# A change to a kernel

A Trainium2 kernel in raw Bass. Each change is traced through the code before it is run; then its result is given, and at the end why.

## The inputs

From the reference program:

~~~python
kernel_name = 'mk_vit_tower_cls_d1_tok_img768_r4_2c2c1e'
~~~

The reference program's inputs, by name, type and shape:

~~~text
x: float32 [16, 96, 96, 3]
cls_tok: float32 [1, 1, 192]
L0_tok_W: float32 [768, 192]
L0_tok_b: float32 [192]
L0_tok_emb_table: float32 [38, 192]
L0_attn_A_log: float32 [192, 16]
L0_attn_D_param: float32 [192]
L0_attn_W_bc: float32 [192, 32]
L0_attn_W_dt: float32 [192, 48]
L0_attn_W_dtp: float32 [48, 192]
L0_attn_b_dt: float32 [192]
L0_attn_rms_scale: float32 [192]
L0_ffn_ln1_g: float32 [192]
L0_ffn_ln1_b: float32 [192]
L0_ffn_qkv_w: float32 [576, 192]
L0_ffn_proj_w: float32 [192, 192]
L0_ffn_proj_b: float32 [192]
L0_ffn_ln2_g: float32 [192]
L0_ffn_ln2_b: float32 [192]
L0_ffn_gate_w: float32 [8, 192]
L0_ffn_gate_b: float32 [8]
L0_ffn_w1: float32 [8, 768, 192]
L0_ffn_b1: float32 [8, 768]
L0_ffn_w2: float32 [8, 192, 768]
L0_ffn_b2: float32 [8, 192]
~~~

## The kernel

This version passes the check below. Parts that the changes do not touch are left out, as marked.

~~~python
import concourse.bass as bass
from concourse import mybir
from contextlib import ExitStack
import numpy as np
BATCH, IMG, CH, PATCH = 16, 96, 3, 16
GRID = IMG // PATCH
NPATCH = GRID * GRID
DIM = 192
PDIM = PATCH * PATCH * CH
TOK = NPATCH + 2
T = BATCH * TOK
GROUPS = 2
GB = (6, 10)
GT = tuple(b * TOK for b in GB)
GP = tuple(b * NPATCH for b in GB)
TMAX = max(GT)
CK = 2
CW = DIM // CK
KP = PDIM // 128
NST = 16
RANK = 48
CPT = 128 // NST
TILES = DIM // CPT
TPC = CW // CPT
SUB = 32
TPS = SUB // CPT
STACKS = DIM // SUB
PARTS = 3
HEADS, HD = 12, 16
HPC = HEADS // CK
HG = 3
HGN = HEADS // HG
PAIRS = tuple(b // 2 for b in GB)
PAIR0 = (0, PAIRS[0], BATCH // 2)
BATCH0 = (0, GB[0], BATCH)
QROWS = 64
EXP, HIDDEN, TOPK = 8, 768, 2
MT = HIDDEN // 128
NTT = tuple(-(-t // 128) for t in GT)
TT = tuple(tuple(min(128 * i, t - 128) for i in range(n)) for t, n in zip(GT, NTT))
TILE0 = (0, NTT[0], sum(NTT))
SLOTS = 4
BANK = 512
SCAN_LAG = 3
def build(nc, a, out):
    f32, bf16, u32 = mybir.dt.float32, mybir.dt.bfloat16, mybir.dt.uint32
    ALU, ACT, AX = mybir.AluOpType, mybir.ActivationFunctionType, mybir.AxisListType
    ctx = ExitStack()
    with ctx:
        def sb(name, shape, dt=f32):
            return ctx.enter_context(nc.sbuf_tensor(name, list(shape), dt))
        def per_group(name, shape, dt=f32):
            return [sb(f"{name}{g}", [n[g] if isinstance(n, tuple) else n for n in shape], dt)
                    for g in range(GROUPS)]
        sems = {}
        def S(name, g=None):
            key = name if g is None else f"{name}_{g}"
            if key not in sems:
                sems[key] = ctx.enter_context(nc.semaphore(key))
            return sems[key]
# ... lines 61 to 74 left out
        w_proj = sb("w_proj", [CW, CK, DIM])
        w_gate = sb("w_gate", [CW, CK, EXP])
        b_gate = sb("b_gate", [128, EXP])
        w1 = sb("w1", [CW, CK, SLOTS, HIDDEN])
        b1 = sb("b1", [128, EXP * MT])
        w2 = sb("w2", [128, SLOTS, MT, DIM])
        b2 = sb("b2", [EXP, DIM])
# ... lines 82 to 91 left out
        EPS_LN, EPS_RMS, CLAMP, ZERO = range(4)
# ... lines 93 to 102 left out
        qT = per_group("qT", [CW, CK, tuple(t + QROWS - TOK for t in GT)])
        t_q = [q[:, :, 0:t] for q, t in zip(qT, GT)]
        t_u = per_group("t_u", [CW, CK, GT])
# ... lines 106 to 134 left out
        aT, x2, rT, tT = lng, t_u, t_l, delta
# ... lines 136 to 142 left out
        cw = per_group("cw", [128, NTT, EXP])
        cwT = [q[0:EXP].rearrange("p c t -> p (c t)")[:, 0:n * 128].rearrange("p (t n) -> p t n", t=n)
               for q, n in zip(sq, NTT)]
        FA = [ctx.enter_context(nc.psum_tensor(f"FA{g}", [128, 2, BANK], f32)) for g in range(GROUPS)]
        FB = [ctx.enter_context(nc.psum_tensor(f"FB{g}", [128, 2, BANK], f32)) for g in range(GROUPS)]
        A0, B0 = FA[0], FB[0]
        UP, DN = FA[1], FB[1]
        block = ctx.enter_context(nc.Block())
        def bcast(ap, axis, n):
            ap = ap.unsqueeze(axis)
            shape = list(ap.shape)
            shape[axis] = n
            return ap.broadcast_to(shape)
        order = schedule()
        LN_ORDER = [(kind, g) for name, *a_ in order if name == "ln_mean" for kind, g in [a_]]
        def ln_no(kind, g):
            return LN_ORDER.index((kind, g)) + 1
        LN_IN = {0: hT, 1: h1, 3: x2}
        LN_OUT = {0: xn, 1: zz, 3: tT}
        def fb_of(kind, g):
            return FB[g] if kind == 0 else B0
        STACKED = 16 * 2 * PARTS
        LOADS = list(range(EXP)) + list(reversed(range(EXP - SLOTS)))
        def weights_in(x):
            e = expert_at(x)
            last = max(i for i, l in enumerate(LOADS) if l == e and (x >= EXP or i < EXP))
            return 16 * sum(l % SLOTS == e % SLOTS for l in LOADS[:last + 1])
        SIGNALS = {"bc_mm": 2, "bc_rep": 2, "qk_mm": 2 * CK, "q_done": CK, "slots": 3, "sp_abs": CK, "sp_max": CK,
                   "dtp_mm": CK, "emb_mm": CK, "rms_done": CK, "x_in": 2, "n1_rep": CK, "proj_mm": CK, "x2": CK,
                   "parts_g": PARTS, "parts_u": PARTS}
        def nth(name, g, n=1):
            return SIGNALS.get(name, 1) * g + n
        def run(steps):
            for name, *args in order:
                if name in steps:
                    steps[name](*args)
        @block.sync
        def _(sp):
            for k in range(0, KP, KP // 2):
                sp.dma_start(w_tok[:, k:k + KP // 2], a["w_tok"][:, k:k + KP // 2]) \
                    .then_inc(S("emb_in", k // (KP // 2)), 16)
                sp.dma_start(patches[:, k:k + KP // 2, 0:GP[0]], a["patches"][:, k:k + KP // 2, 0:GP[0]]) \
                    .then_inc(S("emb_in", k // (KP // 2)), 16)
            sp.dma_start(patches[:, :, GP[0]:], a["patches"][:, :, GP[0]:]).then_inc(S("patches_in", 1), 16)
            for dst, name in ((c_rep, "c_rep"), (c_sum, "c_sum")):
                sp.dma_start(dst[:], a[name]).then_inc(S("scan_const_in"), 16)
            for dst, name in ((w_qkv, "w_qkv"), (w_proj, "w_proj"), (w_gate, "w_gate"), (b_gate, "b_gate"),
                              (b1, "b1"), (b2, "b2"), (c_head, "c_head"), (c_hblk, "c_hblk"), (c_eye, "c_eye"),
                              (c_iota, "c_iota")):
                sp.dma_start(dst[:], a[name]).then_inc(S("attn_w_in"), 16)
            def load_expert(e):
                sp.dma_start(w1[:, :, e % SLOTS, :], a["w1"][:, :, e, :]).then_inc(S("w1_in", e % SLOTS), 16)
                sp.dma_start(w2[:, e % SLOTS], a["w2"][:, e]).then_inc(S("w2_in", e % SLOTS), 16)
            def stack(g):
                for k, what in ((0, 0), (1, 0), (0, 1), (1, 1), (2, 0), (2, 1)):
                    ready, src, dst = (("parts_g", part_g, stk_g), ("parts_u", part_u, stk_u))[what]
                    for p in range(PARTS):
                        if k == 0:
                            sp.wait_ge(S(ready), nth(ready, g, p + 1))
                        sp.dma_start(
                            dst[g][SUB * p:SUB * (p + 1), k:STACKS:CW // SUB, :],
                            src[g][SUB * k:SUB * (k + 1), :, p, :]).then_inc(S(f"stacked{k}", g), 16)
            stack(0)
            for e in range(SLOTS):
                load_expert(e)
            stack(1)
            for e in range(SLOTS, EXP):
                sp.wait_ge(S("down_mm"), downs_before(e - SLOTS + 1))
                load_expert(e)
            for e in reversed(range(EXP - SLOTS)):
                sp.wait_ge(S("down_mm"), downs_before(2 * EXP - SLOTS - e))
                load_expert(e)
            for g in range(GROUPS):
                sp.wait_ge(S("acc_done", g), EXP * NTT[g] + 1)
                for t, lo in enumerate(TT[g]):
                    skip = 128 * t - lo
                    row = sum(GT[:g]) + lo
                    sp.dma_start(out[row + skip:row + 128, :], acc[g][skip:128, t, :]) \
                        .then_inc(S("stored"), 16)
            sp.wait_ge(S("stored"), 16 * sum(NTT))
        CONST_IN, SCAN_W_IN, SCAN_CONST_IN, ATTN_W_IN = 16 * 5, 16 * 3, 16 * 2, 16 * 10
        @block.gpsimd
        def _(pool):
            for g in range(GROUPS):
                pool.memset(qT[g][:, :, GT[g]:], 0.0).then_inc(S("q_pad"), 1)
            def scan(g, j):
                if not 2 <= j < TILES + 2:
                    return
                n = TILES * g + j - 2
                pool.wait_ge(S("scanned"), n + 1)
                if n >= 3:
                    pool.wait_ge(S("summed"), n - 2)
                if j == 2:
                    pool.wait_ge(S("bc_rep"), nth("bc_rep", g, 2))
                nc.gpsimd.tensor_tensor(prod[:, n % 3, 0:GT[g]], hst[:, n % 3, 0:GT[g]], c_repl[g][:], ALU.mult) \
                    .then_inc(S("product"), 1)
            run({"scan": scan})
        @block.scalar
        def _(act):
            A = nc.scalar.activation
            tables = [None]
            def use(which):
                if tables[0] != which:
                    act.add_instruction(mybir.InstLoadActFuncSet(
                        name=nc.get_next_instruction_name(), engine=mybir.EngineType.Activation,
                        act_func_set_id=which, ins=[], outs=[]))
                    tables[0] = which
            for dst, name in ((cols, "cols"), (pos, "pos"), (c_mean, "c_mean"), (c_bias, "c_bias"),
                              (a_log, "a_log")):
                act.dma_start(dst[:], a[name]).then_inc(S("const_in"), 16)
            for dst, name in ((w_dt, "w_dt"), (w_bc, "w_bc"), (w_dtp, "w_dtp")):
                act.dma_start(dst[:], a[name]).then_inc(S("scan_w_in"), 16)
            use(LN_EXP)
            act.wait_ge(S("const_in"), CONST_IN)
            def ln_mean(kind, g):
                act.wait_ge(S("ln_centred"), ln_no(kind, g))
                A(sq[g][:], cen[g][:], ACT.Square).then_inc(S("ln_squared"), 1)
            def ln_var(kind, g):
                n = ln_no(kind, g)
                use(LN_EXP)
                act.wait_ge(S("ln_var"), n)
                A(rs[g][:], fb_of(kind, g)[0:CW, 1, 0:GT[g]], ACT.Ln, bias=c_bias[0:CW, EPS_LN:EPS_LN + 1]) \
                    .then_inc(S("ln_log"), 1)
                act.wait_ge(S("ln_log"), n)
                A(rs[g][:], rs[g][:], ACT.Exp, scale=-0.5).then_inc(S("ln_rstd"), 1)
            def ln1(g):
                use(LN_EXP)
                act.wait_ge(S("ln1_var"), nth("ln1_var", g, 1))
                A(rs2[g], rs2[g], ACT.Ln, bias=c_bias[0:CW, EPS_LN:EPS_LN + 1]).then_inc(S("ln1_log"), 1)
                act.wait_ge(S("ln1_log"), nth("ln1_log", g, 1))
                A(rs2[g], rs2[g], ACT.Exp, scale=-0.5).then_inc(S("ln1_rstd"), 1)
            def bc(g):
                act.wait_ge(S("dt_mm"), nth("dt_mm", g, 1))
                A(dtr[g][:], FB[g][0:RANK, 0, 0:GT[g]], ACT.Copy).then_inc(S("dt_low"), 1)
                act.wait_ge(S("bc_mm"), nth("bc_mm", g, 1))
                A(b_rep[g][:], FA[g][:, 0, 0:GT[g]], ACT.Copy, scale=0.25).then_inc(S("bc_rep"), 1)
                act.wait_ge(S("bc_mm"), nth("bc_mm", g, 2))
                A(c_repl[g][:], FA[g][:, 1, 0:GT[g]], ACT.Copy).then_inc(S("bc_rep"), 1)
            def dtp(g):
                use(LN_EXP)
                for c in range(CK):
                    act.wait_ge(S("dtp_mm"), nth("dtp_mm", g, c + 1))
                    A(t_abs[g][:, c], FB[g][0:CW, c, 0:GT[g]], ACT.Abs, bias=cols[:, c, B_DT:B_DT + 1]) \
                        .then_inc(S("sp_abs"), 1)
                act.wait_ge(S("sp_abs"), nth("sp_abs", g, 2))
                A(t_q[g], t_abs[g][:], ACT.Exp, scale=-1.0).then_inc(S("sp_exp"), 1)
            def softplus(g):
                use(LN_EXP)
                act.wait_ge(S("sp_plus1"), nth("sp_plus1", g, 1))
                A(t_l[g][:], t_u[g][:], ACT.Ln).then_inc(S("sp_ln"), 1)
                act.wait_ge(S("sp_ln"), nth("sp_ln", g, 1))
                A(t_abs[g][:], t_l[g][:], ACT.Exp, scale=-1.0).then_inc(S("sp_inv"), 1)
            def rms(g):
                act.wait_ge(S("sp_done"), nth("sp_done", g, 1))
                A(sq[g][:], delta[g][:], ACT.Square).then_inc(S("rms_sq"), 1)
            def rms_norm(g):
                use(LN_EXP)
                act.wait_ge(S("rms_mm"), nth("rms_mm", g, 1))
                A(rs[g][:], FA[g][0:CW, 0, 0:GT[g]], ACT.Ln, bias=c_bias[0:CW, EPS_RMS:EPS_RMS + 1]) \
                    .then_inc(S("rms_log"), 1)
                act.wait_ge(S("rms_log"), nth("rms_log", g, 1))
                A(rs[g][:], rs[g][:], ACT.Exp, scale=-0.5).then_inc(S("rms_rstd"), 1)
            def clamp(g):
                use(GELU_TANH)
                act.wait_ge(S("rms_done"), nth("rms_done", g, 2))
                A(t_u[g][:], t_q[g], ACT.Tanh, scale=1.0 / HALF,
                  bias=c_bias[0:CW, CLAMP:CLAMP + 1]).then_inc(S("clamp_tanh"), 1)
            def logs(g):
                use(LN_EXP)
                act.wait_ge(S("clamped"), nth("clamped", g, 1))
                A(lng[g][:], delta[g][:], ACT.Ln).then_inc(S("ln_g"), 1)
                act.wait_ge(S("ln_g"), nth("ln_g", g, 1))
                A(t_l[g][:], lng[g][:], ACT.Exp, scale=0.5).then_inc(S("sqrt_g"), 1)
            def scan(g, j):
                if j >= TILES:
                    return
                use(GELU_TANH)
                n = TILES * g + j
                if n == 0:
                    act.wait_ge(S("abias"), 1)
                act.wait_ge(S("spread"), n + 1)
                if n >= 3:
                    act.wait_ge(S("scanned"), n - 2)
                A(abar[:, n % 3, 0:GT[g]], FA[g][:, n % 2, 0:GT[g]], ACT.Tanh, scale=-0.5, bias=abias[:, j:j + 1]) \
                    .then_inc(S("abar"), 1)
            def qk(g):
# ... lines 329 to 336 left out
                for h in range(HPC):
                    A(kM[:, 1, h, 0:GT[g]], B0[0:CW, 1, 0:GT[g]], ACT.Copy, scale=c_head[:, h:h + 1]) \
                        .then_inc(S("k_done"), 1)
            def exps(g):
                use(LN_EXP)
                for p in range(PAIRS[g]):
                    n = PAIR0[g] + p
                    act.wait_ge(S("shifted"), n + 1)
                    A(pr[g][:, p], pr[g][:, p], ACT.Exp, scale=HD ** -0.5).then_inc(S("probs"), 1)
            def probs_t(g, p):
                n = PAIR0[g] + p
                act.wait_ge(S("probs_T"), n + 1)
                if n >= 2:
                    act.wait_ge(S("pv"), n - 1)
                A(prT[:, n % 2], A0[0:HG * TOK, 0, :], ACT.Copy).then_inc(S("probsT_done"), 1)
            def out_t(g, p):
                n = PAIR0[g] + p
                act.wait_ge(S("out_T"), n + 1)
                for c in range(CK):
                    A(aT[g][:, c, 2 * p * TOK:2 * (p + 1) * TOK].rearrange("p (b t) -> p b t", b=2),
                      B0[0:CW, n % 2, 128 * c:128 * c + 128].rearrange("p (b t) -> p b t", b=2)[:, :, 0:TOK],
                      ACT.Copy).then_inc(S("attn_out"), 1)
            def gate_top(g):
                use(GELU_TANH)
                act.wait_ge(S("gate_diff"), nth("gate_diff", g, 1))
                A(gs[:, 1, 0:NTT[g]], gs[:, 0, 0:NTT[g]], ACT.Tanh, scale=0.5).then_inc(S("gate_tanh"), 1)
            def up(x, m):
                n = x * MT + m
                use(GELU_TANH)
                if n == 0:
                    for k in range(CW // SUB):
                        for h in range(GROUPS):
                            act.wait_ge(S(f"stacked{k}", h), STACKED)
                act.wait_ge(S("up_mm"), n + 1)
                if x >= 2 and m == 0:
                    act.wait_ge(S("down_mm"), downs_before(x - 1))
                e = expert_at(x)
                g = x // EXP
                A(act_h[:, x % 2, m, 0:GT[g]], UP[:, n % 2, 0:GT[g]], ACT.Gelu, bias=b1[:, MT * e + m:MT * e + m + 1]) \
                    .then_inc(S("hidden"), 1)
            run({"ln_mean": ln_mean, "ln_var": ln_var, "ln1": ln1, "bc": bc, "dtp": dtp, "softplus": softplus,
                 "rms": rms, "rms_norm": rms_norm, "clamp": clamp, "logs": logs, "scan": scan, "qk": qk,
                 "exps": exps, "probs_t": probs_t, "out_t": out_t, "gate_top": gate_top, "up": up})
        @block.vector
        def _(dve):
            V = nc.vector
            TTE, STT, TS = V.tensor_tensor, V.scalar_tensor_tensor, V.tensor_scalar
            count = [0]
            def chain(ins):
                count[0] += 1
                ins.then_inc(S("dve_chain"), 1)
                dve.wait_ge(S("dve_chain"), count[0])
# ... lines 389 to 393 left out
            def affine(y, scale, shift):
                for c in range(CK):
                    last = TS(y[:, c], y[:, c], cols[:, c, scale:scale + 1], cols[:, c, shift:shift + 1],
                              ALU.mult, ALU.add)
                return last
            def ln_mean(kind, g):
                x = LN_IN[kind][g]
                if kind == 1:
                    dve.wait_ge(S("scan_out"), CK * (g + 1))
                TTE(sq[g][:, 0], x[:, 0], x[:, 1], ALU.add).then_inc(S("ln_presum"), 1)
                dve.wait_ge(S("ln_mean"), ln_no(kind, g))
                TTE(cen[g][:], x[:], bcast(fb_of(kind, g)[0:CW, 0, 0:GT[g]], 1, CK), ALU.subtract) \
                    .then_inc(S("ln_centred"), 1)
            def ln_var(kind, g):
                y = LN_OUT[kind][g]
                dve.wait_ge(S("ln_squared"), ln_no(kind, g))
                TTE(sq[g][:, 0], sq[g][:, 0], sq[g][:, 1], ALU.add).then_inc(S("ln_sqsum"), 1)
                dve.wait_ge(S("ln_rstd"), ln_no(kind, g))
                last = TTE(y[:], cen[g][:], bcast(rs[g][:], 1, CK), ALU.mult)
# ... lines 413 to 419 left out
            def ln1(g):
                dve.wait_ge(S("ln_out"), ln_no(1, g))
                dve.wait_ge(S("ln1_rstd"), nth("ln1_rstd", g, 1))
                chain(TTE(n1[g][:], zz[g][:], bcast(rs2[g], 1, CK), ALU.mult))
                affine(n1[g], LN1_G, LN1_B).then_inc(S("n1_done"), 1)
            def embed(g):
                hv = hT[g][:].rearrange("p c (b t) -> p c b t", t=TOK)
                pe_v = FA[g][0:CW, :, 0:GP[g]].rearrange("p c (b t) -> p c b t", t=NPATCH)
                V.tensor_copy(hv[:, :, :, 0], bcast(cols[:, :, CLS], 2, GB[g])).then_inc(S("slots"), 1)
                V.tensor_copy(hv[:, :, :, 1], bcast(pos[:, :, 0], 2, GB[g])).then_inc(S("slots"), 1)
                dve.wait_ge(S("emb_mm"), nth("emb_mm", g, 2))
                TTE(hv[:, :, :, 2:], pe_v, bcast(posb[:], 2, GB[g]), ALU.add).then_inc(S("slots"), 1)
                dve.wait_ge(S("slots"), nth("slots", g, 3))
            def bc(g):
                dve.wait_ge(S("ln_out"), ln_no(0, g))
                uv = uin[g][:].rearrange("p c (b t) -> p (c b) t", t=TOK)
                xv = xn[g][:].rearrange("p c (b t) -> p (c b) t", t=TOK)
                TTE(uv[:, :, 1:], xv[:, :, 1:], xv[:, :, :-1], ALU.add).then_inc(S("x_in"), 1)
                V.tensor_copy(uv[:, :, 0:1], xv[:, :, 0:1]).then_inc(S("x_in"), 1)
            def dtp(g):
                for c in range(CK):
                    dve.wait_ge(S("sp_abs"), nth("sp_abs", g, c + 1))
                    TS(t_max[g][:, c], FB[g][0:CW, c, 0:GT[g]], cols[:, c, B_DT:B_DT + 1], 0.0, ALU.add, ALU.max) \
                        .then_inc(S("sp_max"), 1)
                dve.wait_ge(S("sp_exp"), nth("sp_exp", g, 1))
                TS(t_u[g][:], t_q[g], 1.0, None, ALU.add).then_inc(S("sp_plus1"), 1)
                dve.wait_ge(S("sp_plus1"), nth("sp_plus1", g, 1))
                STT(out=t_q[g], in0=t_u[g][:], scalar=1.0, in1=t_q[g], op0=ALU.subtract,
                    op1=ALU.subtract).then_inc(S("sp_low"), 1)
            def softplus(g):
                dve.wait_ge(S("sp_max"), nth("sp_max", g, 2))
                dve.wait_ge(S("sp_ln"), nth("sp_ln", g, 1))
                chain(TTE(t_max[g][:], t_max[g][:], t_l[g][:], ALU.add))
                dve.wait_ge(S("sp_inv"), nth("sp_inv", g, 1))
                dve.wait_ge(S("sp_low"), nth("sp_low", g, 1))
                chain(TTE(t_q[g], t_q[g], t_abs[g][:], ALU.mult))
                TTE(delta[g][:], t_max[g][:], t_q[g], ALU.subtract).then_inc(S("sp_done"), 1)
            def rms(g):
                dve.wait_ge(S("rms_sq"), nth("rms_sq", g, 1))
                TTE(sq[g][:, 0], sq[g][:, 0], sq[g][:, 1], ALU.add).then_inc(S("rms_sqsum"), 1)
            def rms_norm(g):
                dve.wait_ge(S("sp_done"), nth("sp_done", g, 1))
                dve.wait_ge(S("rms_rstd"), nth("rms_rstd", g, 1))
                for c in range(CK):
                    STT(out=t_q[g][:, c], in0=delta[g][:, c], scalar=cols[:, c, RMS_S:RMS_S + 1],
                        in1=rs[g][:], op0=ALU.mult, op1=ALU.mult).then_inc(S("rms_done"), 1)
            def clamp(g):
                dve.wait_ge(S("clamp_tanh"), nth("clamp_tanh", g, 1))
                TS(delta[g][:], t_u[g][:], HALF, CENTER, ALU.mult, ALU.add).then_inc(S("clamped"), 1)
            def split(src, parts, g, done):
                V.tensor_copy(parts[:, :, 0], src[:]).then_inc(S(done), 1)
                dve.wait_ge(S(done), nth(done, g, 1))
                chain(TTE(cen[g][:], src[:], parts[:, :, 0], ALU.subtract))
                V.tensor_copy(parts[:, :, 1], cen[g][:]).then_inc(S(done), 1)
                dve.wait_ge(S(done), nth(done, g, 2))
                TTE(parts[:, :, 2], cen[g][:], parts[:, :, 1], ALU.subtract).then_inc(S(done), 1)
                dve.wait_ge(S(done), nth(done, g, 3))
# ... lines 477 to 486 left out
            def scan(g, j):
                n = TILES * g + j
                if j == TPC + SCAN_LAG:
                    scan_output(g, 0)
                if j < TILES:
                    dve.wait_ge(S("spread"), n + 1)
                    if j == 0:
                        dve.wait_ge(S("bc_rep"), nth("bc_rep", g, 2))
                    if n >= 3:
                        dve.wait_ge(S("scanned"), n - 2)
                    TTE(bx[:, n % 3, 0:GT[g]], FB[g][:, 0, 0:GT[g]], b_rep[g][:], ALU.mult).then_inc(S("bx_w"), 1)
                if 1 <= j <= TILES:
                    m = n - 1
                    dve.wait_ge(S("bx_w"), m + 1)
                    dve.wait_ge(S("abar"), m + 1)
                    STT(out=bx[:, m % 3, 0:GT[g]], in0=abar[:, m % 3, 0:GT[g]], scalar=1.0, in1=bx[:, m % 3, 0:GT[g]],
                        op0=ALU.add, op1=ALU.mult).then_inc(S("bx"), 1)
                if 2 <= j <= TILES + 1:
                    m = n - 2
                    dve.wait_ge(S("reset"), m + 1)
                    if m >= 3:
                        dve.wait_ge(S("product"), m - 2)
                    V.tensor_tensor_scan(hst[:, m % 3, 0:GT[g]], abar[:, m % 3, 0:GT[g]], bx[:, m % 3, 0:GT[g]], 0.0,
                                         ALU.mult, ALU.add).then_inc(S("scanned"), 1)
                if 1 <= j <= TILES:
                    dve.wait_ge(S("bx"), n)
                    V.memset(abar[:, (n - 1) % 3, 0:GT[g]:TOK], 0.0).then_inc(S("reset"), 1)
                if j == TILES + SCAN_LAG - 1:
                    scan_output(g, 1)
            def scan_output(g, c):
                n = TILES * g + TPC * (c + 1)
                dve.wait_ge(S("summed"), n)
                chain(STT(out=h1[g][:, c], in0=xn[g][:, c], scalar=cols[:, c, D_PAR:D_PAR + 1],
                          in1=FB[g][0:CW, 1, 0:GT[g]], op0=ALU.mult, op1=ALU.add))
                TTE(h1[g][:, c], h1[g][:, c], hT[g][:, c], ALU.add).then_inc(S("scan_out"), 1)
# ... lines 522 to 535 left out
            def v(g, b):
                dve.wait_ge(S("v_mm"), BATCH0[g] + b + 1)
                if g >= 1 and b == 0:
                    dve.wait_ge(S("pv"), PAIR0[g])
                TTE(vblk[:, b], A0[0:HG * TOK, b % 2, 0:DIM].rearrange("p (i j) -> p i j", i=HGN),
                    bcast(c_hblk[:], 1, HGN), ALU.mult).then_inc(S("v_done"), 1)
            def scores(g, p):
                n = PAIR0[g] + p
                s = B0[:, n % 2, 0:HEADS * TOK].rearrange("p (h k) -> p h k", h=HEADS)
                dve.wait_ge(S("scores"), n + 1)
                chain(V.reduce_max(mx[:, p], s, AX.X))
                TTE(pr[g][:, p].rearrange("p (h k) -> p h k", h=HEADS), s, bcast(mx[:, p], 2, TOK),
                    ALU.subtract).then_inc(S("shifted"), 1)
            def exps(g):
                for p in range(PAIRS[g]):
                    n = PAIR0[g] + p
                    dve.wait_ge(S("probs"), n + 1)
                    V.reduce_sum(sm[:, p], pr[g][:, p].rearrange("p (h k) -> p h k", h=HEADS), AX.X) \
                        .then_inc(S("prob_sum"), 1)
                dve.wait_ge(S("prob_sum"), PAIR0[g + 1])
                chain(V.reciprocal(rsm[:, 0:PAIRS[g]], sm[:, 0:PAIRS[g]]))
            def pv(g, p):
                n = PAIR0[g] + p
                dve.wait_ge(S("pv"), n + 1)
                if p >= 2:
                    dve.wait_ge(S("out_T"), n - 1)
                TTE(ao[g][:, n % 2].rearrange("p (h d) -> p h d", h=HEADS),
                    A0[:, 1, 0:DIM].rearrange("p (h d) -> p h d", h=HEADS),
                    bcast(rsm[:, p], 2, HD), ALU.mult).then_inc(S("attn_norm"), 1)
            def proj(g):
                for c in range(CK):
                    dve.wait_ge(S("proj_mm"), nth("proj_mm", g, c + 1))
                    STT(out=x2[g][:, c], in0=A0[0:CW, c, 0:GT[g]], scalar=cols[:, c, PROJ_B:PROJ_B + 1],
                        in1=zz[g][:, c], op0=ALU.add, op1=ALU.add).then_inc(S("x2"), 1)
                dve.wait_ge(S("x2"), nth("x2", g, 2))
                TTE(rT[g][:], x2[g][:], h1[g][:], ALU.add).then_inc(S("residual"), 1)
            def gate_top(g):
                dve.wait_ge(S("gate_mm"), nth("gate_mm", g, 1))
                k = NTT[g]
                chain(TTE(lg[:, 0:k], A0[:, 0, 0:k * EXP].rearrange("p (t e) -> p t e", t=k),
                          bcast(b_gate[:], 1, k), ALU.add))
                for t in range(NTT[g]):
                    last = V.max(m8[:, t], lg[:, t])
                chain(last)
                TTE(gs[:, 0, 0:k], m8[:, 0:k, 1], m8[:, 0:k, 0], ALU.subtract).then_inc(S("gate_diff"), 1)
                for t in range(NTT[g]):
                    last = V.max_index(i8[:, t], m8[:, t], lg[:, t])
                chain(last)
                V.tensor_copy(i8f[:, 0:k], i8[:, 0:k]).then_inc(S("gate_idx"), 1)
            def gate_weights(g):
                dve.wait_ge(S("gate_tanh"), nth("gate_tanh", g, 1))
                k = NTT[g]
# ... lines 588 to 593 left out
                chain(last)
                TTE(cw[g][:], cwa[:, 0:k], cwb[:, 0:k], ALU.add).then_inc(S("cw"), 1)
                dve.wait_ge(S("cw_T"), nth("cw_T", g, 1))
                V.tensor_copy(cwT[g], A0[0:EXP, 1, 0:k * 128].rearrange("p (t n) -> p t n", t=k)) \
                    .then_inc(S("cwT_done"), 1)
            def acc_init(g):
                dve.wait_ge(S("acc_mm", g), NTT[g])
                last = V.tensor_copy(acc[g][:, 0:2], A0[:, 0, 0:2 * DIM].rearrange("p (t d) -> p t d", t=2))
                if NTT[g] > 2:
                    last = V.tensor_copy(acc[g][:, 2], A0[:, 1, 0:DIM])
                last.then_inc(S("acc_done", g), 1)
            def down(x, t):
                g, e = x // EXP, expert_at(x)
                n = downs_before(x) + t
                dve.wait_ge(S("down_mm"), n + 1)
                dve.wait_ge(S("acc_done", g), NTT[g] * (x % EXP - 1) + t + 2 if x % EXP else 1)
                STT(out=acc[g][:, t], in0=DN[:, n % 2, 0:DIM], scalar=cw[g][:, t, e:e + 1],
                    in1=acc[g][:, t], op0=ALU.mult, op1=ALU.add).then_inc(S("acc_done", g), 1)
            run({"embed": embed, "ln_mean": ln_mean, "ln_var": ln_var, "ln1": ln1, "bc": bc, "dtp": dtp,
                 "softplus": softplus, "rms": rms, "rms_norm": rms_norm, "clamp": clamp, "logs": logs, "scan": scan,
                 "qk": qk, "v": v, "scores": scores, "exps": exps, "pv": pv, "proj": proj,
                 "gate_top": gate_top, "gate_weights": gate_weights, "acc_init": acc_init, "down": down})
        @block.tensor
        def _(pe):
            MM, TR = nc.tensor.matmul, nc.tensor.transpose
            def both(dst, lhs, rhs, lhs_cols=slice(None)):
                for c in range(CK):
                    last = MM(dst, lhs[:, c, lhs_cols], rhs[:, c], start=(c == 0), stop=(c == CK - 1))
                return last
            def mean_of(dst, sums):
                return MM(dst, c_mean[:], sums[:, 0], start=True, stop=True)
            def embed(g):
                if g:
                    pe.wait_ge(S("patches_in", g), 16)
                for k in range(KP):
                    if g == 0 and k % (KP // 2) == 0:
                        pe.wait_ge(S("emb_in", k // (KP // 2)), 32)
                    for c in range(CK):
                        last = MM(FA[g][0:CW, c, 0:GP[g]], w_tok[:, k, CW * c:CW * (c + 1)],
                                  patches[:, k, sum(GP[:g]):sum(GP[:g + 1])], start=(k == 0), stop=(k == KP - 1))
                        if k == KP - 1:
                            last.then_inc(S("emb_mm"), 1)
            def ln_mean(kind, g):
                if kind == 0:
                    pe.wait_ge(S("const_in"), CONST_IN)
                if kind == 1 and g >= 1:
                    pe.wait_ge(S("acc_done", g - 1), 1)
                pe.wait_ge(S("ln_presum"), ln_no(kind, g))
                mean_of(fb_of(kind, g)[0:CW, 0, 0:GT[g]], sq[g]).then_inc(S("ln_mean"), 1)
            def ln_var(kind, g):
                pe.wait_ge(S("ln_sqsum"), ln_no(kind, g))
                mean_of(fb_of(kind, g)[0:CW, 1, 0:GT[g]], sq[g]).then_inc(S("ln_var"), 1)
            def bc(g):
                pe.wait_ge(S("scan_w_in"), SCAN_W_IN)
                pe.wait_ge(S("ln_out"), ln_no(0, g))
                both(FB[g][0:RANK, 0, 0:GT[g]], w_dt, xn[g]).then_inc(S("dt_mm"), 1)
                for i in range(2):
                    for c in range(CK):
                        last = MM(FA[g][:, i, 0:GT[g]], w_bc[:, c, i], xn[g][:, c],
                                  start=(c == 0), stop=(c == CK - 1))
                    last.then_inc(S("bc_mm"), 1)
            def dtp(g):
                pe.wait_ge(S("dt_low"), nth("dt_low", g, 1))
                for c in range(CK):
                    MM(FB[g][0:CW, c, 0:GT[g]], w_dtp[:, CW * c:CW * (c + 1)], dtr[g][:], start=True, stop=True) \
                        .then_inc(S("dtp_mm"), 1)
            def rms(g):
                pe.wait_ge(S("rms_sqsum"), nth("rms_sqsum", g, 1))
                pe.wait_ge(S("bc_rep"), nth("bc_rep", g, 1))
                mean_of(FA[g][0:CW, 0, 0:GT[g]], sq[g]).then_inc(S("rms_mm"), 1)
            def scan(g, j):
                if j < TILES:
                    spread(g, j)
                if SCAN_LAG <= j:
                    state_sum(g, j - SCAN_LAG)
# ... lines 669 to 683 left out
            def state_sum(g, j):
                n = TILES * g + j
                c, jj = j // TPC, j % TPC
                pe.wait_ge(S("product"), n + 1)
                if jj == 0 and c >= 1:
                    pe.wait_ge(S("scan_out"), CK * g + c)
                lo = CW - CPT - CPT * jj
                MM(FB[g][0:CW, 1, 0:GT[g]], c_sum[:, lo:lo + CW], prod[:, n % 3, 0:GT[g]], start=(jj == 0),
                   stop=(jj == TPC - 1)).then_inc(S("summed"), 1)
            def qk(g):
                if g == 0:
                    pe.wait_ge(S("attn_w_in"), ATTN_W_IN)
                pe.wait_ge(S("n1_done"), nth("n1_done", g, 1))
                for bank, base in ((A0, 0), (B0, DIM)):
                    for c in range(CK):
                        both(bank[0:CW, c, 0:GT[g]], w_qkv, n1[g], slice(base + CW * c, base + CW * (c + 1))) \
                            .then_inc(S("qk_mm"), 1)
# ... lines 701 to 748 left out
            def out_t(g, p):
# ... lines 750 to 758 left out
                last.then_inc(S("out_T"), 1)
            def proj(g):
                pe.wait_ge(S("attn_out"), CK * PAIR0[g + 1])
                for c in range(CK):
                    both(A0[0:CW, c, 0:GT[g]], w_proj, aT[g], slice(CW * c, CW * (c + 1))) \
                        .then_inc(S("proj_mm"), 1)
            def gate_top(g):
                pe.wait_ge(S("ln_out"), ln_no(3, g))
                for t, lo in enumerate(TT[g]):
                    for c in range(CK):
                        last = MM(A0[:, 0, EXP * t:EXP * (t + 1)], tT[g][:, c, lo:lo + 128], w_gate[:, c],
                                  start=(c == 0), stop=(c == CK - 1))
                last.then_inc(S("gate_mm"), 1)
            def gate_weights(g):
                pe.wait_ge(S("cw"), nth("cw", g, 1))
                for t in range(NTT[g]):
                    last = TR(A0[0:EXP, 1, 128 * t:128 * (t + 1)], cw[g][:, t], c_eye[:])
                last.then_inc(S("cw_T"), 1)
            def acc_init(g):
                pe.wait_ge(S("cwT_done"), nth("cwT_done", g, 1))
                pe.wait_ge(S("residual"), nth("residual", g, 1))
# ... lines 780 to 785 left out
                    last.then_inc(S("acc_mm", g), 1)
            def up(x, m):
                n = MT * x + m
                e, g = expert_at(x), x // EXP
                if m == 0:
                    pe.wait_ge(S("w1_in", e % SLOTS), weights_in(x))
                if n >= 2:
                    pe.wait_ge(S("hidden"), n - 1)
                else:
                    pe.wait_ge(S("abar"), GROUPS * TILES)
                both(UP[:, n % 2, 0:GT[g]], w1[:, :, e % SLOTS], tT[g], slice(128 * m, 128 * (m + 1))) \
                    .then_inc(S("up_mm"), 1)
            def down(x, t):
                e = expert_at(x)
                if t == 0:
                    pe.wait_ge(S("hidden"), MT * (x + 1))
                    pe.wait_ge(S("w2_in", e % SLOTS), weights_in(x))
                g = x // EXP
                n = downs_before(x) + t
                if n < 2:
                    pe.wait_ge(S("scan_out"), GROUPS * CK)
                else:
                    first = downs_before(EXP)
                    h, before = (0, 0) if n - 2 < first else (1, first)
                    pe.wait_ge(S("acc_done", h), n - 2 - before + 2)
                for m in range(MT):
                    last = MM(DN[:, n % 2, 0:DIM], act_h[:, x % 2, m, TT[g][t]:TT[g][t] + 128],
                              w2[:, e % SLOTS, m], start=(m == 0), stop=(m == MT - 1))
                last.then_inc(S("down_mm"), 1)
            run({"embed": embed, "ln_mean": ln_mean, "ln_var": ln_var, "bc": bc, "dtp": dtp, "rms": rms,
                 "scan": scan, "qk": qk, "v": v, "scores": scores, "probs_t": probs_t, "pv": pv,
                 "out_t": out_t, "proj": proj, "gate_top": gate_top, "gate_weights": gate_weights,
                 "acc_init": acc_init, "up": up, "down": down})
def expert_at(x):
    return x if x < EXP else 2 * EXP - 1 - x
def downs_before(x):
    return NTT[0] * min(x, EXP) + NTT[1] * max(x - EXP, 0)
def schedule():
    def front(g):
        return [(("embed", g), 1), (("ln_mean", 0, g), 2), (("ln_var", 0, g), 3), (("bc", g), 1),
                (("dtp", g), 3), (("softplus", g), 3), (("rms", g), 1), (("rms_norm", g), 2),
                (("clamp", g), 2), (("logs", g), 4)]
    def scan(g):
        return [(("scan", g, j), 1) for j in range(TILES + SCAN_LAG)]
    def attention(g):
        steps = [(("ln_mean", 1, g), 3), (("ln_var", 1, g), 3), (("ln1", g), 3), (("qk", g), 0)]
        for b in range(GB[g]):
            steps.append((("v", g, b), 0))
            if b % 2:
                steps.append((("scores", g, b // 2), 1))
        steps.append((("exps", g), 3))
        n = PAIRS[g]
        for p in range(n + 2):
            if p < n:
                steps.append((("probs_t", g, p), 1))
            if 1 <= p < n + 1:
                steps.append((("pv", g, p - 1), 1))
            if p >= 2:
                steps.append((("out_t", g, p - 2), 1))
        return steps + [(("proj", g), 3), (("ln_mean", 3, g), 3), (("ln_var", 3, g), 4),
                        (("gate_top", g), 3), (("gate_weights", g), 2), (("acc_init", g), 1)]
    def experts(g):
        steps, n = [], NTT[g]
        for e in range(EXP + 1):
            t = 0
            for m in range(MT):
                if e < EXP:
                    steps.append((("up", EXP * g + e, m), UP_US[g]))
                if e >= 1 and (m + 1) * n // MT > t:
                    steps.append((("down", EXP * g + e - 1, t), 1.9))
                    t += 1
        return steps
    def weave(main, filler):
        order, filler, room = [], list(filler), 0
        for step, free in main:
            order.append(step)
            room += free
            while filler and room > 0:
                order.append(filler[0][0])
                room -= filler.pop(0)[1]
        return order + [step for step, _ in filler]
    UP_US = (0.8, 1.3)
    order = [step for step, _ in front(0)]
    order += weave(scan(0), [(step, 2) for step, _ in front(1)])
    order += weave(scan(1), [(step, 1) for step, _ in attention(0)])
    order += weave(attention(1), experts(0))
    return order + [step for step, _ in experts(1)]
LO, HI = 0.0001, 10.0
CENTER, HALF = (HI + LO) / 2.0, (HI - LO) / 2.0
LN_EPS, RMS_EPS = 1e-05, 1e-06
LN_EXP, GELU_TANH = 6, 10
def constants():
# ... lines 878 to 885 left out
    bias = np.tile(np.array([LN_EPS, RMS_EPS, -CENTER / HALF, 0.0], np.float32), (128, 1))
    return {
# ... lines 888 to 893 left out
        "c_iota": np.tile(np.arange(EXP, dtype=np.float32), (128, 1)),
        "c_bias": bias,
    }
def layouts(x, cls_tok, L0_tok_W, L0_tok_b, L0_tok_emb_table, L0_attn_A_log, L0_attn_D_param, L0_attn_W_bc,
# ... lines 898 to 900 left out
    def chunked(w):
        return w.reshape(CK, CW, -1).transpose(1, 0, 2)
# ... lines 903 to 906 left out
    return {
# ... lines 908 to 911 left out
        "w_bc": np.tile(chunked(L0_attn_W_bc).reshape(CW, CK, 2, 1, NST), (CPT, 1)).reshape(CW, CK, 2, 128),
# ... lines 913 to 924 left out
def kernel(**inputs):
# ... lines 926 to 930 left out
    for name, v in data.items():
        v = np.ascontiguousarray(v)
        arrays[f"{name}_dram"] = v
        aps[name] = nc.dram_tensor(f"{name}_dram", v.shape, mybir.dt.from_np(v.dtype), kind="ExternalInput").ap()
    out = nc.dram_tensor("out_dram", (T, DIM), mybir.dt.float32, kind="ExternalOutput").ap()
# ... lines 936 to 939 left out
~~~

## The check

Each version is built for the chip and then run in the instruction-level simulator with its race detector on. The run must end, and the outputs must be finite and agree with the reference within bounds. A version can fail by a data race, a semaphore race, a deadlock, NaN or inf, wrong values, a read of memory that it has not written, or a refusal by the build. The simulator fills memory that was never written with NaN and refuses most reads of bytes that still belong to an earlier tile.

## Change 1, to the kernel above

~~~diff
--- before.py
+++ after.py
@@ -39,16 +39,21 @@
 NTT = tuple(-(-t // 128) for t in GT)
 TT = tuple(tuple(min(128 * i, t - 128) for i in range(n)) for t, n in zip(GT, NTT))
 TILE0 = (0, NTT[0], sum(NTT))
-SLOTS = 4
+SLOTS = 2
+PLACES = GROUPS * EXP
 BANK = 512
 SCAN_LAG = 3
 def build(nc, a, out):
-    f32, bf16, u32 = mybir.dt.float32, mybir.dt.bfloat16, mybir.dt.uint32
+    f32, f32r, bf16, u32 = mybir.dt.float32, mybir.dt.float32r, mybir.dt.bfloat16, mybir.dt.uint32
     ALU, ACT, AX = mybir.AluOpType, mybir.ActivationFunctionType, mybir.AxisListType
     ctx = ExitStack()
     with ctx:
+        place = {}
         def sb(name, shape, dt=f32):
+            place[name] = -(-nc.sbuf_base // 32) * 32
             return ctx.enter_context(nc.sbuf_tensor(name, list(shape), dt))
+        def over(old, name, shape, dt):
+            return nc.alloc_sbuf_tensor_at(name, list(shape), dt, offset=place[old])
         def per_group(name, shape, dt=f32):
             return [sb(f"{name}{g}", [n[g] if isinstance(n, tuple) else n for n in shape], dt)
                     for g in range(GROUPS)]
@@ -75,7 +80,9 @@
         w_proj = sb("w_proj", [CW, CK, DIM])
         w_gate = sb("w_gate", [CW, CK, EXP])
         b_gate = sb("b_gate", [128, EXP])
-        w1 = sb("w1", [CW, CK, SLOTS, HIDDEN])
+        w1_raw = sb("w1_raw", [CW, CK, HIDDEN])
+        w1_hi = sb("w1_hi", [CW, CK, SLOTS, HIDDEN], f32r)
+        w1_lo = sb("w1_lo", [CW, CK, SLOTS, HIDDEN], f32r)
         b1 = sb("b1", [128, EXP * MT])
         w2 = sb("w2", [128, SLOTS, MT, DIM])
         b2 = sb("b2", [EXP, DIM])
@@ -143,6 +150,8 @@
         cw = per_group("cw", [128, NTT, EXP])
         cwT = [q[0:EXP].rearrange("p c t -> p (c t)")[:, 0:n * 128].rearrange("p (t n) -> p t n", t=n)
                for q, n in zip(sq, NTT)]
+        tT_hi = [over(f"t_u{g}", f"tT_hi{g}", [CW, CK, GT[g]], f32r) for g in range(GROUPS)]
+        tT_lo = [over(f"qT{g}", f"tT_lo{g}", [CW, CK, GT[g]], f32r) for g in range(GROUPS)]
         FA = [ctx.enter_context(nc.psum_tensor(f"FA{g}", [128, 2, BANK], f32)) for g in range(GROUPS)]
         FB = [ctx.enter_context(nc.psum_tensor(f"FB{g}", [128, 2, BANK], f32)) for g in range(GROUPS)]
         A0, B0 = FA[0], FB[0]
@@ -162,11 +171,6 @@
         def fb_of(kind, g):
             return FB[g] if kind == 0 else B0
         STACKED = 16 * 2 * PARTS
-        LOADS = list(range(EXP)) + list(reversed(range(EXP - SLOTS)))
-        def weights_in(x):
-            e = expert_at(x)
-            last = max(i for i, l in enumerate(LOADS) if l == e and (x >= EXP or i < EXP))
-            return 16 * sum(l % SLOTS == e % SLOTS for l in LOADS[:last + 1])
         SIGNALS = {"bc_mm": 2, "bc_rep": 2, "qk_mm": 2 * CK, "q_done": CK, "slots": 3, "sp_abs": CK, "sp_max": CK,
                    "dtp_mm": CK, "emb_mm": CK, "rms_done": CK, "x_in": 2, "n1_rep": CK, "proj_mm": CK, "x2": CK,
                    "parts_g": PARTS, "parts_u": PARTS}
@@ -190,9 +194,14 @@
                               (b1, "b1"), (b2, "b2"), (c_head, "c_head"), (c_hblk, "c_hblk"), (c_eye, "c_eye"),
                               (c_iota, "c_iota")):
                 sp.dma_start(dst[:], a[name]).then_inc(S("attn_w_in"), 16)
-            def load_expert(e):
-                sp.dma_start(w1[:, :, e % SLOTS, :], a["w1"][:, :, e, :]).then_inc(S("w1_in", e % SLOTS), 16)
-                sp.dma_start(w2[:, e % SLOTS], a["w2"][:, e]).then_inc(S("w2_in", e % SLOTS), 16)
+            def load_w1(x):
+                if x >= 1:
+                    sp.wait_ge(S("w1_lo"), x)
+                sp.dma_start(w1_raw[:], a["w1"][:, :, x % EXP, :]).then_inc(S("w1_in"), 16)
+            def load_w2(x):
+                if x >= SLOTS:
+                    sp.wait_ge(S("down_mm"), downs_before(x - SLOTS + 1))
+                sp.dma_start(w2[:, x % SLOTS], a["w2"][:, x % EXP]).then_inc(S("w2_in", x % SLOTS), 16)
             def stack(g):
                 for k, what in ((0, 0), (1, 0), (0, 1), (1, 1), (2, 0), (2, 1)):
                     ready, src, dst = (("parts_g", part_g, stk_g), ("parts_u", part_u, stk_u))[what]
@@ -203,22 +212,24 @@
                             dst[g][SUB * p:SUB * (p + 1), k:STACKS:CW // SUB, :],
                             src[g][SUB * k:SUB * (k + 1), :, p, :]).then_inc(S(f"stacked{k}", g), 16)
             stack(0)
-            for e in range(SLOTS):
-                load_expert(e)
+            load_w1(0)
+            load_w2(0)
+            load_w2(1)
             stack(1)
-            for e in range(SLOTS, EXP):
-                sp.wait_ge(S("down_mm"), downs_before(e - SLOTS + 1))
-                load_expert(e)
-            for e in reversed(range(EXP - SLOTS)):
-                sp.wait_ge(S("down_mm"), downs_before(2 * EXP - SLOTS - e))
-                load_expert(e)
-            for g in range(GROUPS):
+            def store(g):
                 sp.wait_ge(S("acc_done", g), EXP * NTT[g] + 1)
                 for t, lo in enumerate(TT[g]):
                     skip = 128 * t - lo
                     row = sum(GT[:g]) + lo
                     sp.dma_start(out[row + skip:row + 128, :], acc[g][skip:128, t, :]) \
                         .then_inc(S("stored"), 16)
+            for x in range(1, PLACES):
+                load_w1(x)
+                if x + 1 < PLACES and x >= 1:
+                    load_w2(x + 1)
+                if x == EXP + SLOTS:
+                    store(0)
+            store(1)
             sp.wait_ge(S("stored"), 16 * sum(NTT))
         CONST_IN, SCAN_W_IN, SCAN_CONST_IN, ATTN_W_IN = 16 * 5, 16 * 3, 16 * 2, 16 * 10
         @block.gpsimd
@@ -236,7 +247,11 @@
                     pool.wait_ge(S("bc_rep"), nth("bc_rep", g, 2))
                 nc.gpsimd.tensor_tensor(prod[:, n % 3, 0:GT[g]], hst[:, n % 3, 0:GT[g]], c_repl[g][:], ALU.mult) \
                     .then_inc(S("product"), 1)
-            run({"scan": scan})
+            def split_w1(x):
+                pool.wait_ge(S("w1_hi"), x + 1)
+                nc.gpsimd.tensor_tensor(w1_lo[:, :, x % SLOTS], w1_raw[:], w1_hi[:, :, x % SLOTS].bitcast(f32),
+                                        ALU.subtract).then_inc(S("w1_lo"), 1)
+            run({"scan": scan, "split_w1": split_w1})
         @block.scalar
         def _(act):
             A = nc.scalar.activation
@@ -360,23 +375,23 @@
                 use(GELU_TANH)
                 act.wait_ge(S("gate_diff"), nth("gate_diff", g, 1))
                 A(gs[:, 1, 0:NTT[g]], gs[:, 0, 0:NTT[g]], ACT.Tanh, scale=0.5).then_inc(S("gate_tanh"), 1)
+            def split_w1(x):
+                act.wait_ge(S("w1_in"), 16 * (x + 1))
+                if x >= SLOTS:
+                    act.wait_ge(S("up_mm"), MT * (x - SLOTS + 1))
+                A(w1_hi[:, :, x % SLOTS], w1_raw[:], ACT.Copy).then_inc(S("w1_hi"), 1)
             def up(x, m):
                 n = x * MT + m
                 use(GELU_TANH)
-                if n == 0:
-                    for k in range(CW // SUB):
-                        for h in range(GROUPS):
-                            act.wait_ge(S(f"stacked{k}", h), STACKED)
+                g, e = x // EXP, x % EXP
                 act.wait_ge(S("up_mm"), n + 1)
                 if x >= 2 and m == 0:
                     act.wait_ge(S("down_mm"), downs_before(x - 1))
-                e = expert_at(x)
-                g = x // EXP
                 A(act_h[:, x % 2, m, 0:GT[g]], UP[:, n % 2, 0:GT[g]], ACT.Gelu, bias=b1[:, MT * e + m:MT * e + m + 1]) \
                     .then_inc(S("hidden"), 1)
             run({"ln_mean": ln_mean, "ln_var": ln_var, "ln1": ln1, "bc": bc, "dtp": dtp, "softplus": softplus,
                  "rms": rms, "rms_norm": rms_norm, "clamp": clamp, "logs": logs, "scan": scan, "qk": qk,
-                 "exps": exps, "probs_t": probs_t, "out_t": out_t, "gate_top": gate_top, "up": up})
+                 "exps": exps, "probs_t": probs_t, "out_t": out_t, "gate_top": gate_top, "split_w1": split_w1, "up": up})
         @block.vector
         def _(dve):
             V = nc.vector
@@ -569,6 +584,10 @@
                         in1=zz[g][:, c], op0=ALU.add, op1=ALU.add).then_inc(S("x2"), 1)
                 dve.wait_ge(S("x2"), nth("x2", g, 2))
                 TTE(rT[g][:], x2[g][:], h1[g][:], ALU.add).then_inc(S("residual"), 1)
+            def tokens(g):
+                dve.wait_ge(S("ln_out"), ln_no(3, g))
+                chain(V.tensor_copy(tT_hi[g][:], tT[g][:]))
+                TTE(tT_lo[g][:], tT[g][:], tT_hi[g][:].bitcast(f32), ALU.subtract).then_inc(S("tokens_split"), 1)
             def gate_top(g):
                 dve.wait_ge(S("gate_mm"), nth("gate_mm", g, 1))
                 k = NTT[g]
@@ -603,7 +622,7 @@
                     last = V.tensor_copy(acc[g][:, 2], A0[:, 1, 0:DIM])
                 last.then_inc(S("acc_done", g), 1)
             def down(x, t):
-                g, e = x // EXP, expert_at(x)
+                g, e = x // EXP, x % EXP
                 n = downs_before(x) + t
                 dve.wait_ge(S("down_mm"), n + 1)
                 dve.wait_ge(S("acc_done", g), NTT[g] * (x % EXP - 1) + t + 2 if x % EXP else 1)
@@ -612,7 +631,8 @@
             run({"embed": embed, "ln_mean": ln_mean, "ln_var": ln_var, "ln1": ln1, "bc": bc, "dtp": dtp,
                  "softplus": softplus, "rms": rms, "rms_norm": rms_norm, "clamp": clamp, "logs": logs, "scan": scan,
                  "qk": qk, "v": v, "scores": scores, "exps": exps, "pv": pv, "proj": proj,
-                 "gate_top": gate_top, "gate_weights": gate_weights, "acc_init": acc_init, "down": down})
+                 "gate_top": gate_top, "gate_weights": gate_weights, "acc_init": acc_init,
+                 "tokens": tokens, "down": down})
         @block.tensor
         def _(pe):
             MM, TR = nc.tensor.matmul, nc.tensor.transpose
@@ -786,21 +806,27 @@
                     last.then_inc(S("acc_mm", g), 1)
             def up(x, m):
                 n = MT * x + m
-                e, g = expert_at(x), x // EXP
+                g, s = x // EXP, x % SLOTS
                 if m == 0:
-                    pe.wait_ge(S("w1_in", e % SLOTS), weights_in(x))
+                    pe.wait_ge(S("w1_lo"), x + 1)
+                if x % EXP == 0 and m == 0:
+                    pe.wait_ge(S("tokens_split"), g + 1)
                 if n >= 2:
                     pe.wait_ge(S("hidden"), n - 1)
                 else:
                     pe.wait_ge(S("abar"), GROUPS * TILES)
-                both(UP[:, n % 2, 0:GT[g]], w1[:, :, e % SLOTS], tT[g], slice(128 * m, 128 * (m + 1))) \
-                    .then_inc(S("up_mm"), 1)
+                dst = UP[:, n % 2, 0:GT[g]]
+                for c in range(CK):
+                    hi, lo = (w[:, c, s, 128 * m:128 * (m + 1)] for w in (w1_hi, w1_lo))
+                    MM(dst, hi, tT_hi[g][:, c], start=(c == 0), stop=False)
+                    MM(dst, hi, tT_lo[g][:, c], start=False, stop=False)
+                    last = MM(dst, lo, tT_hi[g][:, c], start=False, stop=(c == CK - 1))
+                last.then_inc(S("up_mm"), 1)
             def down(x, t):
-                e = expert_at(x)
+                g, s = x // EXP, x % SLOTS
                 if t == 0:
                     pe.wait_ge(S("hidden"), MT * (x + 1))
-                    pe.wait_ge(S("w2_in", e % SLOTS), weights_in(x))
-                g = x // EXP
+                    pe.wait_ge(S("w2_in", s), 16 * (x // SLOTS + 1))
                 n = downs_before(x) + t
                 if n < 2:
                     pe.wait_ge(S("scan_out"), GROUPS * CK)
@@ -810,14 +836,12 @@
                     pe.wait_ge(S("acc_done", h), n - 2 - before + 2)
                 for m in range(MT):
                     last = MM(DN[:, n % 2, 0:DIM], act_h[:, x % 2, m, TT[g][t]:TT[g][t] + 128],
-                              w2[:, e % SLOTS, m], start=(m == 0), stop=(m == MT - 1))
+                              w2[:, s, m], start=(m == 0), stop=(m == MT - 1))
                 last.then_inc(S("down_mm"), 1)
             run({"embed": embed, "ln_mean": ln_mean, "ln_var": ln_var, "bc": bc, "dtp": dtp, "rms": rms,
                  "scan": scan, "qk": qk, "v": v, "scores": scores, "probs_t": probs_t, "pv": pv,
                  "out_t": out_t, "proj": proj, "gate_top": gate_top, "gate_weights": gate_weights,
                  "acc_init": acc_init, "up": up, "down": down})
-def expert_at(x):
-    return x if x < EXP else 2 * EXP - 1 - x
 def downs_before(x):
     return NTT[0] * min(x, EXP) + NTT[1] * max(x - EXP, 0)
 def schedule():
@@ -842,17 +866,19 @@
                 steps.append((("pv", g, p - 1), 1))
             if p >= 2:
                 steps.append((("out_t", g, p - 2), 1))
-        return steps + [(("proj", g), 3), (("ln_mean", 3, g), 3), (("ln_var", 3, g), 4),
+        return steps + [(("proj", g), 3), (("ln_mean", 3, g), 3), (("ln_var", 3, g), 4), (("tokens", g), 0),
                         (("gate_top", g), 3), (("gate_weights", g), 2), (("acc_init", g), 1)]
     def experts(g):
         steps, n = [], NTT[g]
         for e in range(EXP + 1):
-            t = 0
+            x, t = EXP * g + e, 0
             for m in range(MT):
                 if e < EXP:
-                    steps.append((("up", EXP * g + e, m), UP_US[g]))
+                    steps.append((("up", x, m), UP_US[g]))
+                if e < EXP and m == 1 and x + 1 < PLACES:
+                    steps.append((("split_w1", x + 1), 0))
                 if e >= 1 and (m + 1) * n // MT > t:
-                    steps.append((("down", EXP * g + e - 1, t), 1.9))
+                    steps.append((("down", x - 1, t), 1.92))
                     t += 1
         return steps
     def weave(main, filler):
@@ -864,10 +890,11 @@
                 order.append(filler[0][0])
                 room -= filler.pop(0)[1]
         return order + [step for step, _ in filler]
-    UP_US = (0.8, 1.3)
+    UP_US = (0.6, 1.0)
     order = [step for step, _ in front(0)]
     order += weave(scan(0), [(step, 2) for step, _ in front(1)])
     order += weave(scan(1), [(step, 1) for step, _ in attention(0)])
+    order.insert(-8, ("split_w1", 0))
     order += weave(attention(1), experts(0))
     return order + [step for step, _ in experts(1)]
 LO, HI = 0.0001, 10.0
~~~

### Trace

1. Hunks in order.
 - Constants: `SLOTS` 4→2, `PLACES` = 16, dtype `f32r`.
 - `sb` records `place[name]`; `over` allocates at a recorded offset.
 - `w1` becomes `w1_raw` (one place), `w1_hi` and `w1_lo` (two slots, f32r); `w2` shrinks to two slots.
 - `tT_hi` lies over `t_u`, `tT_lo` over `qT`.
 - `LOADS`, `weights_in` and `expert_at` go; experts run 0..7 for both groups.
 - Sync queue: `load_w1`, `load_w2`, a new load loop, `store(0)` inside it. Semaphores `w1_in`, `w1_lo`, `w2_in`, `down_mm`.
 - Pool: `split_w1` after scan steps, `w1_hi`→`w1_lo`.
 - Scalar: `split_w1`, and `up` loses its `stacked` waits.
 - Vector: `tokens`, `down` index.
 - Tensor: `up` runs six matmuls per step, `down` uses slot `s`.
 - Schedule: `tokens`, `split_w1(x + 1)` at m == 1, `split_w1(0)` at `insert(-8, ...)`, new costs.

2. Space. Old `w1` took 2·4·768·4 = 24576 bytes per partition and old `w2` 4·6·192·4 = 18432. The new tensors take 6144 + 12288 + 12288 for w1 and 9216 for w2, which is 39936 against 43008. The total shrinks. The `over` tensors add nothing: `tT_lo0` needs 2·228·4 = 1824 bytes inside `qT0` with 2·254·4 = 2032, and `tT_hi0` equals `t_u0` in size.

3. Are the overlaid bytes free when `tokens(g)` writes? `t_u` is `x2`; its readers are the residual add and `ln_mean(3, g)`, on the vector engine before `tokens`, and the mean chain to `ln_out` follows them. `qT[g]` is read by the scores matmuls of group g, whose results pass through softmax, `proj` and `ln_out(3, g)`. `tokens` waits on `S("ln_out")`. The unprinted aliases of lines 106 to 134 cannot be checked.

4. Operands. `w1_hi` is written by ACT Copy SBUF→SBUF, `w1_lo` by a Pool subtract with both inputs in SBUF, `tT_hi` and `tT_lo` by the vector engine. No PSUM operand reaches Pool. Each matmul has both operands in f32r and 228 or 380 output columns, below 512. The first matmul of each group has `start=(c == 0)`, and only c = 0's first one starts. The Trainium skill does not say more on float32r producers.

5. The removed `stacked` waits. They ordered the first `act_h` write after all stacking DMAs. Now `up(0, 0)` on ACT waits `up_mm` ≥ 1, and PE issues that only after `abar` ≥ 48. Every `abar` waits for its `spread`, and `spread` reads the stacks. Its own waits are in lines left out, so this closes only as far as `spread` waits for its input.

6. Where does `split_w1(0)` land? Attention(0) costs up to before `proj` add to 9 + 3 + 3 + 9 = 24, so `proj` is released at the 25th scan step and `ln_mean(3, 0)` would need the 28th. There are 27. The tail is scan(1,25), scan(1,26), ln_mean, ln_var, tokens, gate_top, gate_weights, acc_init: eight entries. The split goes before scan(1,25). ACT waits `w1_in` ≥ 16, from `load_w1(0)`, issued after `stack(0)` with no wait of its own. Pool then waits `w1_hi` ≥ 1. This completes, and the remaining product follows.

7. First expert trips. NTT = (ceil(228/128), ceil(380/128)) = (2, 3). In block e = 0 the order is up(0,0), up(0,1), split_w1(1), up(0,2)..up(0,5). `split_w1(1)` on ACT waits `w1_in` ≥ 32. The sync queue after `stack(1)` runs x = 1: `load_w1(1)` waits `w1_lo` ≥ 1, satisfied by step 6, then loads. So `w1_in` reaches 32 and this trip runs. `w1_lo` reaches 2.

8. What does the sync queue do next? Still in x = 1: `load_w2(2)`, since 2 < 16. It has `sp.wait_ge(S("down_mm"), downs_before(x - SLOTS + 1))` with x = 2, thus `down_mm` ≥ downs_before(1) = 2. Only after that does the loop reach `load_w1(2)`. The queue is in order, so the third w1 load waits for both downs of expert place 0.

9. Block e = 1. The condition `(m + 1) * n // MT > t` with n = 2: m = 2 gives 6 // 6 = 1 > 0, so down(0,0); m = 5 gives 2 > 1, so down(0,1). The order is up(1,0), up(1,1), split_w1(2), up(1,2), down(0,0), up(1,3), up(1,4), up(1,5), down(0,1). `weave` pops the filler from its front, so interleaving attention(1) keeps this order.

10. Can `split_w1(2)` on ACT pass? It waits `w1_in` ≥ 48, which needs `load_w1(2)`. By step 8 that needs `down_mm` ≥ 2, so down(0,1) on PE.

11. Can PE reach down(0,1)? `up` waits `hidden` ≥ n − 1. up(1,2), n = 8, needs 7: ACT's up(1,0) supplies it. down(0,0) needs `hidden` ≥ 6 and `w2_in` slot 0 ≥ 16, both available; `down_mm` becomes 1. up(1,3), n = 9, needs 8: ACT's up(1,1). up(1,4), n = 10, needs 9: that is ACT's up(1,2), which stands behind `split_w1(2)` in ACT program order. PE stops there, before down(0,1).

12. The cycle: ACT at `w1_in` ≥ 48 → sync queue at `down_mm` ≥ 2 → PE at `hidden` ≥ 9 → ACT. Could another source raise any of these? `w1_in` is raised only by `load_w1`, `down_mm` only by PE `down`, `hidden` only by ACT `up`. The slot reuse wait in `split_w1(2)`, `up_mm` ≥ 6, is met and does not matter. Timing cannot break the cycle, as every wait is a fixed count.

13. Remaining places. `w1_raw` reuse is guarded by `w1_lo` ≥ x, which follows the ACT read through `w1_hi`. `w1_lo` slot reuse on Pool is behind `w1_hi`, itself behind `up_mm`. `w2_in` counts 16·(x // 2 + 1) match one DMA per place on each slot. `store(0)` sits after x = 10. None of these is reached wrongly before the cycle.

14. Weighing. The circular wait at expert place 1 is certain on every schedule, from printed lines only. The less certain items, float32r handling and unprinted aliases, showed no fault. The forecast is that the run stops with ACT, PE and the sync queue waiting on each other.

Verdict before the run: it deadlocks (chance of passing: 3 in 100).

### Result

The version deadlocked.

~~~text
DeadlockException: Deadlock detected!
simulate(): machine quiescent with 57 timeline(s) still parked — deadlock:
  core 0 I-127: parked on SemWait { wait: SyncWait { sync_type: semaphore, id: 117, ant_name: Some("down_mm"), wait_mode: sem_ge_imm, wait_value: Some(2), wait_reg: None }, receive_overhead_ns: 0 }
  core 0 I-1795: parked on SemWait { wait: SyncWait { sync_type: semaphore, id: 158, ant_name: Some("ln1_rstd"), wait_mode: sem_ge_imm, wait_value: Some(2), wait_reg: None }, receive_overhead_ns: 7 }
  core 0 I-2628: parked on SemWait { wait: SyncWait { sync_type: semaphore, id: 172, ant_name: Some("hidden"), wait_mode: sem_ge_imm, wait_value: Some(9), wait_reg: None }, receive_overhead_ns: 29 }
[cut]
~~~

## Trying a fix

Steps 8 to 12 found this: `down_mm` at 2 is the sync queue in `load_w2(2)`, `hidden` at 9 is PE in up(1,4). `ln1_rstd` at 2 is the vector engine, held up behind ACT; ACT's line is cut. A repair must issue `load_w1(2)` before that `down_mm` wait.

~~~diff
--- before.py
+++ after.py
@@ -226,6 +226,6 @@
             for x in range(1, PLACES):
                 load_w1(x)
-                if x + 1 < PLACES and x >= 1:
-                    load_w2(x + 1)
+                if x >= SLOTS:
+                    load_w2(x)
                 if x == EXP + SLOTS:
                     store(0)
~~~

Now `load_w1(x)` precedes `load_w2(x)`, whose `down_mm` wait needs only downs of place x - 2, scheduled in block x - 1. `split_w1(x + 1)` stands in block x, so each wait points to earlier steps. Places 2 to 15 still get one `w2` load each, and `store(0)` waits for downs already passed. The remaining risks are the later group's overlays in left-out lines and float32r accuracy, which the deadlock hid; both look modest. Chance of passing: 86 in 100.

The patched version passed the check.

The run confirms that the reorder removes the deadlock; the patched version was not run on a chip. It cures the fault and keeps the split and the two slots. `load_w1(x + 1)` still stands behind the downs of place x − 2. "A repair must issue `load_w1(2)` before" is too strong: `split_w1(2)` could stand after `down(0, 1)`, or the `w2` loads could use another queue.

## Why change 1 failed

The rule comes from the code: a queue runs its waits in program order, so a load must not stand behind a wait for work that needs that load. Before the change no such circle closed: `load_expert(4)` waited for expert 0's downs, long before `up(4, 0)`, and ACT had no split ahead of its `up` steps.

A chip would hang too (not run): the Trainium skill's page Debugging Trainium Hangs names unsatisfiable semaphore waits as a cause.

The trace in hindsight. The forecast was right. Steps 8 to 12 decided it.

Step 6 is false in "costs up to before `proj` add to 9 + 3 + 3 + 9 = 24" and in "would need the 28th". The fillers there enter as `[(step, 1) for step, _ in attention(0)]`: 4 + 6 + 3 + 1 + 9 = 23 steps precede `proj`, and `ln_mean(3, 0)` follows the 25th scan step. `proj` itself follows the 24th scan step, not the 25th. The last eight entries are `ln_mean`, scan(1,25), `ln_var`, scan(1,26), `tokens`, `gate_top`, `gate_weights`, `acc_init`, so the tail that step 6 lists is in the wrong order, and the split goes directly before `ln_mean(3, 0)`, not directly before scan(1,25). The split still completes, so the cycle stands.

Step 5 rested on left-out lines of `spread`, and step 3 on unprinted aliases. The patched version keeps both, and its pass settles them only for the simulator.

To carry over. When loads with different reuse waits share one in-order queue, check for each load which wait stands ahead of it, and whether the work that satisfies that wait itself needs the load behind it. Run the first slot-reuse trip by hand across all queues.
